# Causal-mask seeding of the attention score banks rebuilt from half-height matmuls, with a second identity and mask pair built on GpSimd

A Trainium2 kernel in raw Bass, reviewed for correctness before it was run.

## The reference

~~~python
import numpy as np
import jax
import jax.numpy as jnp
def _softmax(x, axis=-1):
    return jax.nn.softmax(x, axis=axis)
def _gelu(x):
    return jax.nn.gelu(x, approximate=True)
def _silu(x):
    return jax.nn.silu(x)
def _sigmoid(x):
    return jax.nn.sigmoid(x)
def _layernorm(x, axis=-1, eps=1e-05):
    m = jnp.mean(x, axis=axis, keepdims=True)
    v = jnp.var(x, axis=axis, keepdims=True)
    return (x - m) / jnp.sqrt(v + eps)
def _scatter_add(tgt, idx, src, axis=0):
    return tgt.at[idx].add(src)
def _segment_sum(src, seg, n):
    return jax.ops.segment_sum(src, seg, n)
kernel_name = 'mk_prb_d1_jaxref_r4_1e84d6'
def setup_inputs(seed: int=0):
    np.random.seed(seed)
    _w = jnp.asarray
    def _L0_attn_setup():
        import jax, jax.numpy as jnp
        import numpy as np
        N_HEADS = 16
        HEAD_DIM = 64
        ROPE_THETA = 10000.0
        EPS = 1e-06
        def _rmsnorm(x, w):
            rms = jnp.sqrt(jnp.mean(jnp.square(x), axis=-1, keepdims=True) + EPS)
            return x / rms * w
        def _rope(x, cos, sin):
            x1, x2 = jnp.split(x, 2, axis=-1)
            return jnp.concatenate([x1 * cos - x2 * sin, x1 * sin + x2 * cos], axis=-1)
        key = jax.random.key(seed)
        ks = jax.random.split(key, 3)
        B, T, C = (2, 512, 256)
        x = jax.random.normal(ks[0], (B, T, C), dtype=jnp.float32)
        wqkv = jax.random.normal(ks[1], (3 * N_HEADS * HEAD_DIM, C), dtype=jnp.float32) * C ** (-0.5)
        wo = jax.random.normal(ks[2], (C, N_HEADS * HEAD_DIM), dtype=jnp.float32) * (N_HEADS * HEAD_DIM) ** (-0.5)
        q_norm_w = jnp.ones((HEAD_DIM,), dtype=jnp.float32)
        k_norm_w = jnp.ones((HEAD_DIM,), dtype=jnp.float32)
        return {'x': x, 'wqkv': wqkv, 'wo': wo, 'q_norm_w': q_norm_w, 'k_norm_w': k_norm_w}
    _L0_attn_in = _L0_attn_setup()
    def _L0_ffn_setup():
        import jax, jax.numpy as jnp
        import numpy as np
        B, S, H, E = (2, 2048, 256, 8)
        SCALE = 0.5
        key = jax.random.key(seed)
        k1, k2 = jax.random.split(key)
        x = jax.random.normal(k1, (B, S, H), dtype=jnp.float32)
        gate_w = jax.random.normal(k2, (E, H), dtype=jnp.float32) * 0.02
        coeff = SCALE * (1.0 + 0.05 * jnp.arange(E, dtype=jnp.float32))
        expert_w = coeff[:, None, None] * jnp.eye(H, dtype=jnp.float32)
        return {'x': x, 'gate_w': gate_w, 'expert_w': expert_w}
    _L0_ffn_in = _L0_ffn_setup()
    _d = {'L0_attn_x': _L0_attn_in['x'], 'L0_attn_wqkv': _L0_attn_in['wqkv'], 'L0_attn_wo': _L0_attn_in['wo'], 'L0_attn_q_norm_w': _L0_attn_in['q_norm_w'], 'L0_attn_k_norm_w': _L0_attn_in['k_norm_w'], 'L0_ffn_gate_w': _L0_ffn_in['gate_w'], 'L0_ffn_expert_w': _L0_ffn_in['expert_w']}
    _x0 = _d['L0_attn_x']
    _d['L0_attn_x'] = jax.random.normal(jax.random.fold_in(jax.random.key(seed), 1), (16, 512, 256), dtype=_x0.dtype)
    del _x0
    return _d
def reference(L0_attn_x, L0_attn_wqkv, L0_attn_wo, L0_attn_q_norm_w, L0_attn_k_norm_w, L0_ffn_gate_w, L0_ffn_expert_w):
    def _L0_attn_ref(x, wqkv, wo, q_norm_w, k_norm_w):
        import jax, jax.numpy as jnp
        import numpy as np
        N_HEADS = 16
        HEAD_DIM = 64
        ROPE_THETA = 10000.0
        EPS = 1e-06
        def _rmsnorm(x, w):
            rms = jnp.sqrt(jnp.mean(jnp.square(x), axis=-1, keepdims=True) + EPS)
            return x / rms * w
        def _rope(x, cos, sin):
            x1, x2 = jnp.split(x, 2, axis=-1)
            return jnp.concatenate([x1 * cos - x2 * sin, x1 * sin + x2 * cos], axis=-1)
        B, T, C = x.shape
        H, D = (N_HEADS, HEAD_DIM)
        qkv = jnp.einsum('btc,oc->bto', x, wqkv)
        q, k, v = jnp.split(qkv, 3, axis=-1)
        def to_heads(t):
            return t.reshape(B, T, H, D).transpose(0, 2, 1, 3)
        q, k, v = (to_heads(q), to_heads(k), to_heads(v))
        q = _rmsnorm(q, q_norm_w)
        k = _rmsnorm(k, k_norm_w)
        inv_freq = 1.0 / ROPE_THETA ** (jnp.arange(0, D, 2, dtype=jnp.float32) / D)
        freqs = jnp.arange(T, dtype=jnp.float32)[:, None] * inv_freq
        cos, sin = (jnp.cos(freqs), jnp.sin(freqs))
        q = _rope(q, cos, sin)
        k = _rope(k, cos, sin)
        scale = D ** (-0.5)
        attn = jnp.einsum('bhtd,bhsd->bhts', q, k) * scale
        causal = jnp.tril(jnp.ones((T, T), dtype=bool))
        attn = jnp.where(causal, attn, -jnp.inf)
        attn = jax.nn.softmax(attn.astype(jnp.float32), axis=-1).astype(q.dtype)
        out = jnp.einsum('bhts,bhsd->bhtd', attn, v)
        out = out.transpose(0, 2, 1, 3).reshape(B, T, H * D)
        return jnp.einsum('bte,ce->btc', out, wo)
    def _L0_ffn_ref(x, gate_w, expert_w):
        import jax, jax.numpy as jnp
        import numpy as np
        B, S, H, E = (2, 2048, 256, 8)
        SCALE = 0.5
        scores = jnp.einsum('bsh,eh->bse', x, gate_w)
        chosen = jnp.argmax(scores, axis=-1)
        onehot = jax.nn.one_hot(chosen, gate_w.shape[0], dtype=x.dtype)
        expert_out = jnp.einsum('bsh,efh->bsef', x, expert_w)
        return x + jnp.einsum('bsef,bse->bsf', expert_out, onehot)
    x = L0_attn_x
    xn = _layernorm(x, axis=-1)
    x = x + _L0_attn_ref(xn, L0_attn_wqkv, L0_attn_wo, L0_attn_q_norm_w, L0_attn_k_norm_w) + _L0_ffn_ref(xn, L0_ffn_gate_w, L0_ffn_expert_w)
    return x
_drawn_inputs = setup_inputs
def setup_inputs(seed=0):
    import zlib
    import numpy as np
    out = dict(_drawn_inputs(seed))
    spreads = {'L0_attn_q_norm_w': (1.0, 0.6), 'L0_attn_k_norm_w': (1.0, 0.6)}
    factors = {}
    for name, (base, spread) in spreads.items():
        noise = np.random.default_rng([zlib.crc32(name.encode()), seed]).standard_normal(out[name].shape)
        drawn = base * np.exp(spread * noise) if base else spread * noise
        out[name] = jnp.asarray(drawn.astype(out[name].dtype))
    for name, factor in factors.items():
        out[name] = (out[name] * factor).astype(out[name].dtype)
    return out
~~~

## The kernel before

This version passed the check below.

Parts that the change does not touch are left out, as marked.

~~~python
from contextlib import ExitStack
from functools import lru_cache
import numpy as np
import concourse.bass as bass
from concourse import mybir
from concourse.alu_op_type import AluOpType as ALU
ACT = mybir.ActivationFunctionType
AX = mybir.AxisListType
F32 = mybir.dt.float32
F32R = mybir.dt.float32r
BF16 = mybir.dt.bfloat16
U32 = mybir.dt.uint32
I32 = mybir.dt.int32
P = 128
HEADS = 16
D = 64
HEADS_OF_PAIR = 2
PAIRS = HEADS // HEADS_OF_PAIR
SCALE = D ** -0.5
RMS_EPS = 1e-6
LN_EPS = 1e-5
MASKED = -1e30
TERMS = ((0, 0), (0, 1), (1, 0))
ITEMS = (1, 3, 2, 0)
BANKS = 4
GROUP = 2
DEPTH = 3
LAST = (1, 1, 1, 2, 2, 2, 3, 3, 3, 4, 4, 4, 5, 5, 5)
STATS_PAIR = 4
NORM_PAIR = 5
XT_PAIR = 6
START_PAIR = 1
CHOOSE_PAIR = 7
class Seen:
    def __init__(self, eng):
        self.eng, self.n = eng, {}
    def __call__(self, sem, by=1):
        self.n[sem] = self.n.get(sem, 0) + by
        return self.n[sem]
def block_program(nc, x, wqkv_t, wo_t, norm_w, rope_cos, rope_sin, expert_t, out):
    B, T, C = x.shape
    NT = T // P
    NC = C // P
    E = expert_t.shape[2]
    PW = 2 * D
    U = B * PAIRS
    G = B // GROUP
    GT = GROUP * NT
    NS = GT + E - 1
    assert PW == P and E == PAIRS and C == 2 * P and T == 512 and B % GROUP == 0 and GROUP == 2
    x_rows = x.rearrange("b (t p) c -> b p t c", p=P)
    out_rows = out.rearrange("b (t p) c -> b p t c", p=P)
    with ExitStack() as ctx:
        def sb(name, shape, dt=F32):
            return ctx.enter_context(nc.sbuf_tensor(name, shape, dt))
        def sem(name):
            return ctx.enter_context(nc.semaphore(name))
        w_qkv = sb("w_qkv", [P, 2, NC, E + PAIRS * 3 * PW], F32R)
        w_out = sb("w_out", [P, 2, PAIRS, C], F32R)
        t_cos = sb("t_cos", [P, NT, 2, D])
        t_sin = sb("t_sin", [P, NT, 2, D])
        nw = sb("nw", [P, 2, D])
        ident = sb("ident", [P, P])
        ident_b = sb("ident_b", [P, P], BF16)
        mask_b = sb("mask_b", [P, P], BF16)
        counts_i = sb("counts_i", [P, NS], I32)
        tile_no = sb("tile_no", [P, NS])
        thresholds = sb("thresholds", [P, GT])
        tri_b = sb("tri_b", [P, P], BF16)
        ones_b = sb("ones_b", [P, P], BF16)
        before = sb("before", [P, E, E])
        neg_half = sb("neg_half", [P, 2, 4])
        xin = sb("xin", [P, NT, C])
        xn = sb("xn", [P, GROUP, NT, C])
        acc = sb("acc", [P, 4, NT, C])
        xn_t = sb("xn_t", [P, 2, NC, T], F32R)
        ln_stat = sb("ln_stat", [P, NT, 6])
        ln_mv = sb("ln_mv", [P, NT, 2])
        ln_ve = sb("ln_ve", [P, NT])
        ln_rstd = sb("ln_rstd", [P, NT])
        top = sb("top", [P, NT, 8])
        top_i = sb("top_i", [P, NT, 8], U32)
        chosen = sb("chosen", [P, NT])
        onehot = sb("onehot", [P, GT, E])
        onehot_b = sb("onehot_b", [P, (GT + 1) * E], BF16)
        rank = sb("rank", [P, GT + 1, E])
        filled = sb("filled", [P, E, GT])
        tiles_of_e = sb("tiles_of_e", [P, E])
        earlier = sb("earlier", [P, E, E])
        first_tile = sb("first_tile", [P, E])
        end_tile = sb("end_tile", [P, E])
        passed = sb("passed", [P, NS, E])
        tile_expert = sb("tile_expert", [P, NS])
        tile_expert_i = sb("tile_expert_i", [P, 2, NS], I32)
        slot_of_e = sb("slot_of_e", [P, GT, E])
        slot = sb("slot", [P, GT])
        slot_i = sb("slot_i", [P, 2, GT], U32)
        w_tile = sb("w_tile", [P, DEPTH, 2, NC, C], F32R)
        x_rows_s = sb("x_rows_s", [P, DEPTH, C])
        x_cols_s = sb("x_cols_s", [P, DEPTH, 2, NC, P], F32R)
        y_rows_s = sb("y_rows_s", [P, 2, C])
        y_back = sb("y_back", [P, NT, C])
        scores_g = sb("scores_g", [P, NT, E])
        qk_cos = sb("qk_cos", [P, 2, 2 * PW])
        qk_sin = sb("qk_sin", [P, 2, 2 * PW])
        qk_rot = sb("qk_rot", [P, NT, 2 * PW])
        qk_sq = sb("qk_sq", [P, 2, 4, D + 1])
        ss = sb("ss", [P, NT, 4])
        rms_inv = sb("rms_inv", [P, NT, 4])
        v = sb("v", [P, 3, NT, PW])
        q_t = sb("q_t", [P, 2, T], F32R)
        k_t = sb("k_t", [P, 2, T], F32R)
        prob = sb("prob", [P, 2, sum(range(1, NT + 1)) * P])
        prob_t = sb("prob_t", [P, 2, NT, T])
        neg_max = sb("neg_max", [P, NT, 2])
        row_sum = sb("row_sum", [P, 2, NT, 2])
        sum_inv = sb("sum_inv", [P, NT, 2])
        o_t = sb("o_t", [P, 2, 4, T], F32R)
        w_dram = nc.dram_tensor("w_dram", [E, P, 2, NC, C], F32).ap()
        x_dram = [nc.dram_tensor(f"x_dram{n}", [NS * P, C], F32).ap() for n in range(2)]
        y_dram = [nc.dram_tensor(f"y_dram{n}", [NS * P, C], F32).ap() for n in range(2)]
        ps_s = [ctx.enter_context(nc.psum_tensor(f"ps_s{i}", [P, 2, 512], F32)) for i in range(2)]
        ps_g = [ctx.enter_context(nc.psum_tensor(f"ps_g{i}", [P, 512], F32)) for i in range(BANKS)]
        s_consts_pool = sem("s_consts_pool")
        s_tables = sem("s_tables")
        s_x_first = sem("s_x_first")
        s_w_hi = sem("s_w_hi")
        s_iota_dve = sem("s_iota_dve")
        s_pool_self = sem("s_pool_self")
        s_dve_self = sem("s_dve_self")
        s_masks_pe = sem("s_masks_pe")
        w_loaded = [sem(f"w_loaded{i}") for i in range(6)]
        s_w_free = sem("s_w_free")
        s_x_loaded = sem("s_x_loaded")
        s_x_free = sem("s_x_free")
        s_var_pool = sem("s_var_pool")
        s_rstd_dve = sem("s_rstd_dve")
        s_xn_pe = sem("s_xn_pe")
        s_xt = sem("s_xt")
        s_xt_hi = sem("s_xt_hi")
        s_xt_lo = sem("s_xt_lo")
        s_gate = sem("s_gate")
        s_qkv = sem("s_qkv")
        s_sums = sem("s_sums")
        s_v = sem("s_v")
        s_products = sem("s_products")
# ... lines 147 to 198 left out
        def gate_cols(u):
            return E if pair_of(u) == 0 else 0
        def tile(t):
            return slice(t * P, (t + 1) * P)
        def width(k):
            return (ITEMS[k] + 1) * P
        def turns_x(u):
            return pair_of(u) == XT_PAIR and 0 <= batch_of(u) and batch_of(u) + 1 < B
# ... lines 207 to 218 left out
        def back_in(u):
            for b in range(B):
                g, half = divmod(b, GROUP)
                if u == (U + half if g == G - 1 else g * GROUP * PAIRS + 28 + 3 * half):
                    return b
            return None
        def added_in(u):
            for b in range(B):
                g, half = divmod(b, GROUP)
                if u == (U + 1 + half if g == G - 1 else min(U, g * GROUP * PAIRS + 30 + 3 * half)):
                    return b
            return None
# ... lines 231 to 236 left out
        def narrow(k):
            return ITEMS[k] <= 1
        def pt_parts(k):
            return ((0, 2),) if narrow(k) else ((0, 1), (1, 2))
# ... lines 241 to 283 left out
        def row_parts(b):
            return (slice(0, 2), slice(2, NT)) if b == B - 1 else (slice(0, NT),)
        def scatters(u):
            for n in range(3):
# ... lines 288 to 306 left out
        def back_sem(b):
            return (s_y_last[b % GROUP], 16 * NT) if b >= B - GROUP else (s_y_back[b % 2], NT * loads(b))
        def loads(i, of=2):
            return 16 * (i // of + 1)
        staged = (prob_t[:, :, :, :].rearrange("p a t n -> p (a t n)"), prob[:, :, :].rearrange("p h n -> p (h n)"),
                  acc[:, 0:2, :, :].rearrange("p a t c -> p (a t c)"))
        def weight_chunks():
            stop = (0, E + 3 * PW, E + PAIRS * 3 * PW // 2, E + PAIRS * 3 * PW)
            places = ((0, 0), (0, stop[1]), (0, 2 * stop[1]), (0, stop[1] + stop[2]), (1, 0), (2, 0))
            for n, (to, at) in enumerate(places):
                c, first, last = n % NC, stop[n // NC], stop[n // NC + 1]
                yield w_qkv[:, :, c, first:last], wqkv_t[:, c, first:last], staged[to][:, at:at + last - first]
        wo_raw = acc[:, 2:4, :, :].rearrange("p a t (n c) -> p (a t n) c", c=C)
        we_raw = y_back[:, :, :].rearrange("p (n k) c -> p n k c", n=2)
        @block.sync
        def _(sp):
            sp.dma_start(xin[:, :, :], x_rows[0]).then_inc(s_x_first, 16)
            for n, (dst, src, raw) in enumerate(weight_chunks()):
                if n == 2:
                    for dst, table in ((nw[:, :, :], norm_w), (t_cos[:, :, 0, :], rope_cos), (t_sin[:, :, 0, :], rope_sin)):
                        sp.dma_start(dst, table).then_inc(s_consts_pool, 16)
                sp.dma_start(raw, src).then_inc(w_loaded[n], 16)
            sp.dma_start(wo_raw, wo_t).then_inc(s_wo_loaded, 16)
            sp.wait_ge(s_x_zero, 1)
            for n in range(2):
                sp.dma_start(x_dram[n].rearrange("(s p) c -> p s c", p=P),
                             xn[:, 1, 0:1, :].to_broadcast([P, NS, C])).then_inc(s_zeroed, 16)
            for e in range(2):
                sp.dma_start(we_raw[:, e, :, :], expert_t[:, :, e, :]).then_inc(s_we_loaded[e], 16)
            def fetch(i):
                g, s = divmod(i, NS)
                if i >= DEPTH:
                    sp.wait_ge(s_xs_t, i - DEPTH + 1)
                    sp.wait_ge(s_expert, i - DEPTH + 1)
                sp.wait_ge(s_scattered, 16 * GT * (g + 1))
                sp.dma_start(x_rows_s[:, i % DEPTH, :], x_dram[g % 2][s * P:(s + 1) * P, :])\
                    .then_inc(s_xs_loaded[i % DEPTH], 16)
                sp.wait_ge(s_tiles, g + 1)
                for n in range(2):
                    sp.wait_ge(s_we_stored[n], 16 * E // 2)
                e = sp.value_load(tile_expert_i[0:1, g % 2, s:s + 1], min_val=0, max_val=E - 1)
                sp.dma_start(w_tile[:, i % DEPTH, :, :, :].rearrange("p a c n -> p (a c n)").bitcast(F32),
                             w_dram[bass.ds(e, 1), :, :, :, :].rearrange("e p a c n -> p (e a c n)"))\
                    .then_inc(s_w_tile[i % DEPTH], 16)
            def store(i):
                g, s = divmod(i, NS)
                sp.wait_ge(s_ys, i + 1)
                sp.dma_start(y_dram[g % 2][s * P:(s + 1) * P, :], y_rows_s[:, i % 2, :]).then_inc(s_y_stored[i % 2], 16)
            def unit(u):
                if 0 <= u < E:
                    sp.wait_ge(s_we_split, u + 1)
                    sp.dma_start(w_dram[u], w_tile[:, u % 2, :, :, :].bitcast(F32)).then_inc(s_we_stored[u % 2], 16)
                    if u + 2 < E:
                        sp.dma_start(we_raw[:, u % 2, :, :], expert_t[:, :, u + 2, :]).then_inc(s_we_loaded[u % 2], 16)
                b = batch_of(u)
                if live(u) and pair_of(u) == START_PAIR and b + 1 < B:
                    sp.wait_ge(s_x_free, b + 1)
                    sp.dma_start(xin[:, :, :], x_rows[b + 1]).then_inc(s_x_loaded, 16)
                if u == E + 2:
                    for i in range(DEPTH):
                        fetch(i)
                for i in sorted_tiles(u):
                    store(i)
                    if i + DEPTH < G * NS:
                        fetch(i + DEPTH)
                b = added_in(u)
                if b is not None:
                    for n, rows in enumerate(row_parts(b)):
                        sp.wait_ge(s_y_added, b + 1 + n)
                        sp.dma_start(out_rows[b][:, rows, :], acc[:, b % 4, rows, :]).then_inc(s_out_stored[b % 2], 16)
            for u in units:
                unit(u)
            for n in range(2):
                sp.wait_ge(s_out_stored[n], 16 * (B // 2 + n))
        @block.gpsimd
        def _(pool):
            seen = Seen(pool)
            pool.memset(ident[:, :], 0.0)
            pool.memset(ident_b[:, :], 0.0)
            pool.memset(mask_b[:, :], 0.0)
            pool.memset(tri_b[:, :], 0.0)
            pool.memset(ones_b[:, :], 1.0)
            pool.memset(before[:, :, :], 0.0)
            pool.memset(onehot_b[:, GT * E:], 0.0)
            pool.memset(xn[:, 1, 0, :], 0.0).then_inc(s_x_zero, 1)
            pool.memset(neg_half[:, :, :], -0.5)
            pool.memset(qk_sq[:, :, :, D:D + 1], D * RMS_EPS)
            pool.iota(counts_i[:, :], [[1, NS]], base=0, channel_multiplier=0).then_inc(s_pool_self, 1)
            pool.wait_ge(s_pool_self, seen(s_pool_self))
            for m in (ident, ident_b):
                pool.affine_select(out=m[:, :], in_=m[:, :], compare_op=ALU.not_equal, fill=1.0,
                                   base=0, pattern=[[-1, P]], channel_multiplier=1)
            pool.affine_select(out=mask_b[:, :], in_=mask_b[:, :], compare_op=ALU.is_ge, fill=MASKED,
                               base=0, pattern=[[-1, P]], channel_multiplier=1)
            pool.affine_select(out=tri_b[:, :], in_=tri_b[:, :], compare_op=ALU.is_ge, fill=1.0,
                               base=0, pattern=[[-1, P]], channel_multiplier=1).then_inc(s_masks_pe, 1)
            pool.affine_select(out=before[:, :, :], in_=before[:, :, :], compare_op=ALU.is_ge, fill=1.0,
                               base=0, pattern=[[-1, E], [1, E]], channel_multiplier=0)
            pool.tensor_copy(tile_no[:, :], counts_i[:, :]).then_inc(s_iota_dve, 1)
            def row_deviations(b):
                pool.wait_ge(s_var_pool, b + 1)
                pool.tensor_tensor(ln_rstd[:, :], ln_ve[:, :], neg_half[:, 0, :], ALU.pow).then_inc(s_rstd_dve, 1)
            def rotate(u, t):
                cos, sin, rot = [y.rearrange("p (h two d) -> p h two d", two=2, d=D // 2)
                                 for y in (qk_cos[:, t % 2, :], qk_sin[:, t % 2, :], qk_rot[:, t, :])]
                pool.wait_ge(s_products, NT * u + t + 1)
                for a in range(2):
                    r = pool.tensor_tensor(rot[:, :, a, :], cos[:, :, a, :], sin[:, :, 1 - a, :], ALU.add)
                r.then_inc(s_rot, 1)
            def scale(u, ts):
                pool.wait_ge(s_sums, NT * u + ts[-1] + 1)
                pool.tensor_tensor(rms_inv[:, ts[0]:ts[-1] + 1, :], ss[:, ts[0]:ts[-1] + 1, :], neg_half[:, :, :],
                                   ALU.pow).then_inc(s_pool_self, 1)
                pool.wait_ge(s_pool_self, seen(s_pool_self))
                for t in ts:
                    rot = qk_rot[:, t, :].rearrange("p (n d) -> p n d", d=D)
                    r = pool.tensor_tensor(rot, rot, rms_inv[:, t, :].unsqueeze(2).to_broadcast([P, 4, D]), ALU.mult)
                return r
            def scatter_rows(g, ts):
                pool.wait_ge(s_slots, g + 1)
                if g == 0 and ts.start == 0:
                    pool.wait_ge(s_zeroed, 32)
                for t in ts:
                    pool.indirect_dma_start(x_dram[g % 2], bass.IndirectOffsetOnAxis(ap=slot_i[:, g % 2, t:t + 1], axis=0),
                                            xn[:, t // NT, t % NT, :], None).then_inc(s_scattered, 16)
            def gather_rows(b, ts):
                g, half = divmod(b, GROUP)
                for n in range(2):
                    pool.wait_ge(s_y_stored[n], 16 * ((NS * (g + 1) + 1 - n) // 2))
                if 1 <= b < B - GROUP:
                    pool.wait_ge(s_y_added, b)
                for t in ts:
                    at = slot_i[:, g % 2, half * NT + t:half * NT + t + 1]
                    pool.indirect_dma_start(gathered(b)[:, t, :], None, y_dram[g % 2],
                                            bass.IndirectOffsetOnAxis(ap=at, axis=0)).then_inc(back_sem(b)[0], 16)
            def unit(u):
                if live(u + 1):
                    if u >= 0:
                        pool.wait_ge(s_qk_t, 2 * (u + 1))
                    rotate(u + 1, 0)
                    rotate(u + 1, 1)
                    scale(u + 1, (0, 1))
                    rotate(u + 1, 2)
                    rotate(u + 1, 3)
                    scale(u + 1, (2, 3)).then_inc(s_scaled, 1)
                if live(u) and pair_of(u) == STATS_PAIR and batch_of(u) + 1 < B:
                    row_deviations(batch_of(u) + 1)
                if scatters(u):
                    scatter_rows(*scatters(u))
                for b, ts in gathers(u):
                    gather_rows(b, ts)
            row_deviations(0)
            pool.wait_ge(s_consts_pool, 48)
            pool.tensor_scalar(nw[:, 0, :], nw[:, 0, :], SCALE * D, None, ALU.mult)
            for table in (t_cos, t_sin):
                r = pool.tensor_copy(table[:, :, 1, :], table[:, :, 0, :])
            r.then_inc(s_pool_self, 1)
            pool.wait_ge(s_pool_self, seen(s_pool_self))
            for table in (t_cos, t_sin):
                for t in range(NT):
                    r = pool.tensor_tensor(table[:, t, :, :], table[:, t, :, :], nw[:, :, :], ALU.mult)
            r.then_inc(s_tables, 1)
            for u in units:
                unit(u)
        @block.scalar
        def _(act):
            def take_xt(b):
                for c in range(NC):
                    act.wait_ge(s_xt, NC * b + c + 1)
                    act.activation(xn_t[:, 0, c, :], ps_g[xt_bank(b, c)][:, :], ACT.Copy).then_inc(s_xt_hi, 1)
            def take_qkv(u, t):
                gate = gate_cols(u)
                ps = ps_g[qkv_bank(u, t)][:, gate:]
                n = NT * u + t
                act.wait_ge(s_qkv, n + 1)
# ... lines 482 to 491 left out
            def softmax(u, k):
                i, w, n = ITEMS[k], width(k), NT * u + k
                act.wait_ge(s_max, n + 1)
                if n == 0:
                    act.wait_ge(s_w_free, 6)
                for h in range(HEADS_OF_PAIR):
                    r = act.activation(prob[:, h, prob_at(k):prob_at(k) + w], ps_s[n % 2][:, h, 0:w], ACT.Exp, bias=neg_max[:, i, h:h + 1],
                                       scale=1.0, accum_out=row_sum[:, u % 2, k, h:h + 1])
                    r.then_inc(s_prob, 1)
            def take_pt(u, k):
                i, w = ITEMS[k], width(k)
                if u == 0 and k == 0:
                    act.wait_ge(s_w_free, 4)
                for part, (h0, h1) in enumerate(pt_parts(k)):
                    act.wait_ge(s_pt, pt_count(u, k, part))
                    act.activation(prob_t[:, h0:h1, 0:i + 1, tile(i)],
                                   ps_g[g_bank(u + k // 2, f"pt{k}.{part}")][:, 0:(h1 - h0) * w].rearrange("p (h j q) -> p h j q",
                                                                                                 h=h1 - h0, q=P),
                                   ACT.Copy).then_inc(s_prob_t, 1)
            def scale_probs(u, k):
                n, w = NT * u + k, width(k)
                act.wait_ge(s_inv, 2 * u + k // 2 + 1)
                for h in range(HEADS_OF_PAIR):
                    r = act.activation(prob[:, h, prob_at(k):prob_at(k) + w], prob[:, h, prob_at(k):prob_at(k) + w], ACT.Copy, scale=sum_inv[:, k, h:h + 1])
                r.then_inc(s_narrow, 1)
# ... lines 517 to 583 left out
                act.wait_ge(w_loaded[n], 16)
                act.activation(dst[:, 0, :], raw, ACT.Copy).then_inc(s_w_hi, 1)
            high_weights(0)
            high_weights(1)
            take_xt(0)
            for u in units:
                unit(u)
        @block.tensor
        def _(pe):
            until = [() for _ in range(BANKS)]
            def bank(i, *released):
                for sem, n in until[i]:
                    pe.wait_ge(sem, n)
                until[i] = released
                return ps_g[i]
            def product(ps, lhs, rhs, parts):
                for c in parts:
                    for a, b in TERMS:
                        r = pe.matmul(ps, lhs(a, c), rhs(b, c), start=(c == parts[0] and (a, b) == TERMS[0]),
                                      stop=(c == parts[-1] and (a, b) == TERMS[-1]))
                return r
            def transpose_xn(b):
                pe.wait_ge(s_xn_pe, b + 1)
                for c in range(NC):
                    ps = bank(xt_bank(b, c), (s_xt_lo, NC * b + c + 1))
                    for t in range(NT):
                        r = pe.transpose(ps[:, tile(t)], xn[:, b % GROUP, t, tile(c)], ident[:, :])
                    r.then_inc(s_xt, 1)
            def qkv(u, t):
                b, gate = batch_of(u), gate_cols(u)
                at = E - gate + pair_of(u) * 3 * PW
                if pair_of(u) == 0 and t == 0:
                    pe.wait_ge(s_xt_lo, NC * (b + 1))
                if u in (1, PAIRS // 2) and t == 0:
                    pe.wait_ge(s_w_free, 4 if u == 1 else 6)
                n = NT * u + t
                product(bank(qkv_bank(u, t), (s_products, n + 1))[:, 0:gate + 3 * PW], lambda a, c: xn_t[:, a, c, tile(t)],
                        lambda w, c: w_qkv[:, w, c, at:at + gate + 3 * PW], range(NC)).then_inc(s_qkv, 1)
            def transpose_xs(u, i):
                pe.wait_ge(s_xs_loaded[i % DEPTH], loads(i, DEPTH))
                ps = bank(g_bank(u, f"xs{i}"), (s_xs_lo, i + 1))
                for c in range(NC):
                    r = pe.transpose(ps[:, tile(c)], x_rows_s[:, i % DEPTH, tile(c)], ident[:, :])
                r.then_inc(s_xs_t, 1)
            def expert(u, i):
                pe.wait_ge(s_xs_lo, i + 1)
                pe.wait_ge(s_w_tile[i % DEPTH], loads(i, DEPTH))
                product(bank(g_bank(u, f"ex{i}"), (s_ys, i + 1))[:, 0:C], lambda a, c: x_cols_s[:, i % DEPTH, a, c, :],
                        lambda w, c: w_tile[:, i % DEPTH, w, c, :], range(NC)).then_inc(s_expert, 1)
            def ranks(u):
                g, n = ranks_in(u), (GT + 1) * E
                pe.wait_ge(s_onehot, GROUP * (g + 1))
                ps = bank(g_bank(u, "rank"), (s_rank_taken, g + 1))
                pe.matmul(ps[:, 0:n], tri_b[:, :], onehot_b[:, :], start=True, stop=False, skip_group_check=True)
                for back in range(1, GT + 1):
                    r = pe.matmul(ps[:, back * E:n], ones_b[:, :], onehot_b[:, 0:n - back * E], start=False,
                                  stop=(back == GT), skip_group_check=True)
                r.then_inc(s_rank, 1)
            def project(u):
                group, half = projection(u)
                pe.wait_ge(s_o_lo, 2 * group + 2)
                pe.wait_ge(s_wo_split, pair_of(2 * group) + 2)
                ps = bank(g_bank(u, "proj"), (s_proj_added, u - 2))
                for t in (2 * half, 2 * half + 1):
                    r = product(ps[:, (t % 2) * C:(t % 2 + 1) * C], lambda a, n: o_t[:, a, (2 * group + n) % 4, tile(t)],
                                lambda w, n: w_out[:, w, pair_of(2 * group + n), :], range(2))
                r.then_inc(s_proj, 1)
            def transpose_qk(u):
                pe.wait_ge(s_scaled, u + 1)
                for n in range(2):
                    ps = bank(qk_bank(u, n), (s_qk_lo, 2 * u + n + 1))
                    for t in range(NT):
                        r = pe.transpose(ps[:, tile(t)], qk_rot[:, t, tile(1 - n)], ident[:, :])
                    r.then_inc(s_qk_t, 1)
            def scores(u, k0):
                n0 = NT * u + k0
                if k0 == 0:
                    pe.wait_ge(s_qk_lo, 2 * (u + 1))
                if n0 >= 2:
                    pe.wait_ge(s_prob, 2 * n0)
                for n in (n0, n0 + 1):
                    i = ITEMS[n - NT * u]
                    for h in range(HEADS_OF_PAIR):
                        pe.matmul(ps_s[n % 2][:, h, tile(i)], ident_b[:, :], mask_b[:, :], start=True, stop=False,
                                  skip_group_check=True)
                for n in (n0, n0 + 1):
                    i, w = ITEMS[n - NT * u], width(n - NT * u)
                    for m, (a, b) in enumerate(TERMS):
                        for h in range(HEADS_OF_PAIR):
                            rows = slice(h * D, (h + 1) * D)
                            r = pe.matmul(ps_s[n % 2][:, h, 0:w], q_t[rows, a, tile(i)], k_t[rows, b, 0:w],
                                          start=False, stop=(m == 2), skip_group_check=True)
                    r.then_inc(s_scores, 1)
            def transpose_probs(u, k):
                n = NT * u + k
                pe.wait_ge(s_narrow if narrow(k) else s_wide, 2 * u + k // 2 + 1)
                for part, (h0, h1) in enumerate(pt_parts(k)):
                    ps = bank(g_bank(u + k // 2, f"pt{k}.{part}"), (s_prob_t, pt_count(u, k, part)))
                    for h in range(h0, h1):
                        for j in range(ITEMS[k] + 1):
                            r = pe.transpose(ps[:, tile((h - h0) * (ITEMS[k] + 1) + j)], prob[:, h, prob_at(k) + j * P:prob_at(k) + (j + 1) * P], ident[:, :])
                    r.then_inc(s_pt, 1)
            def values(u):
                pe.wait_ge(s_prob_t, pt_count(u, NT - 1, 0))
                ps = bank(g_bank(u + 1, "o"), (s_o_lo, u + 1))
                for j in range(NT):
                    for h in range(HEADS_OF_PAIR):
                        rows = slice(h * D, (h + 1) * D)
                        r = pe.matmul(ps[rows, j * P:], v[:, u % 3, j, rows], prob_t[:, h, j, j * P:],
                                      start=(j == 0), stop=(j == NT - 1), skip_group_check=True)
                r.then_inc(s_o, 1)
            def unit(u):
                tiles = sorted_tiles(u)
                if live(u):
                    scores(u, 0)
                if live(u - 1):
                    transpose_probs(u - 1, 2)
                    transpose_probs(u - 1, 3)
                for i in tiles[0:2]:
                    transpose_xs(u, i)
                if live(u + 1):
                    qkv(u + 1, 3)
                if live(u - 1):
                    values(u - 1)
                for i in tiles[0:1]:
                    expert(u, i)
                for i in tiles[2:3]:
                    transpose_xs(u, i)
                if live(u):
                    scores(u, 2)
                for i in tiles[1:3]:
                    expert(u, i)
                if turns_x(u):
                    transpose_xn(batch_of(u) + 1)
                if projection(u):
                    project(u)
                if live(u + 1):
                    transpose_qk(u + 1)
                if live(u + 2):
                    qkv(u + 2, 0)
                if live(u):
                    transpose_probs(u, 0)
                if live(u + 2):
                    qkv(u + 2, 1)
                    qkv(u + 2, 2)
                if ranks_in(u) is not None:
                    ranks(u)
                if live(u):
                    transpose_probs(u, 1)
            pe.wait_ge(s_masks_pe, 1)
            transpose_xn(0)
            pe.wait_ge(s_w_free, 2)
            for u in units:
                unit(u)
        @block.vector
        def _(dve):
            seen = Seen(dve)
            def own(r):
                r.then_inc(s_dve_self, 1)
                dve.wait_ge(s_dve_self, seen(s_dve_self))
            def row_stats(b):
                if b >= 1:
                    dve.wait_ge(s_x_loaded, 16 * b)
                for t in range(NT):
                    r = dve.bn_stats(ln_stat[:, t, :], xin[:, t, :])
# ... lines 749 to 772 left out
            def choose(b):
# ... lines 774 to 780 left out
                own(dve.tensor_copy(chosen[:, :], top_i[:, :, 0]))
                at = b % GROUP * NT
                for t in range(NT):
                    r = dve.tensor_scalar(onehot[:, at + t, :], tile_no[:, 0:E], chosen[:, t:t + 1], None, ALU.is_equal)
                own(r)
                dve.tensor_copy(onehot_b[:, at * E:(at + NT) * E], onehot[:, at:at + NT, :].rearrange("p t e -> p (t e)"))\
                    .then_inc(s_onehot, 1)
            def take_rank(u):
# ... lines 789 to 805 left out
            def find_tiles(g):
                own(dve.tensor_tensor(end_tile[:, :], first_tile[:, :], tiles_of_e[:, :], ALU.add))
                own(dve.tensor_tensor(passed[:, :, :], tile_no[:, :].unsqueeze(2).to_broadcast([P, NS, E]),
                                      end_tile[:, :].unsqueeze(1).to_broadcast([P, NS, E]), ALU.is_ge))
                own(dve.tensor_reduce(tile_expert[:, :], passed[:, :, :], AX.X, ALU.add))
                own(dve.tensor_scalar(tile_expert[:, :], tile_expert[:, :], float(E - 1), None, ALU.min))
                dve.tensor_copy(tile_expert_i[:, g % 2, :], tile_expert[:, :]).then_inc(s_tiles, 1)
            def take_xs(u, i):
                dve.wait_ge(s_xs_hi, i + 1)
                dve.tensor_tensor(x_cols_s[:, i % DEPTH, 1, :, :].rearrange("p c t -> p (c t)"),
                                  ps_g[g_bank(u, f"xs{i}")][:, 0:C],
                                  x_cols_s[:, i % DEPTH, 0, :, :].rearrange("p c t -> p (c t)").bitcast(F32), ALU.subtract)\
                    .then_inc(s_xs_lo, 1)
            def add_experts(b, rows):
                dve.wait_ge(*back_sem(b))
                dve.wait_ge(s_proj_added, PAIRS * b + (PAIRS if rows.stop == NT else PAIRS - 1))
                dve.tensor_tensor(acc[:, b % 4, rows, :], acc[:, b % 4, rows, :], gathered(b)[:, rows, :], ALU.add)\
                    .then_inc(s_y_added, 1)
            def split_weights(n):
# ... lines 825 to 845 left out
            def row_max(u, k):
                i, w = ITEMS[k], width(k)
                dve.wait_ge(s_scores, NT * u + k + 1)
                dve.tensor_reduce(neg_max[:, i, :], ps_s[(NT * u + k) % 2][:, :, 0:w], AX.X, ALU.max, negate=True).then_inc(s_max, 1)
            def scale_probs(u, k0):
                dve.wait_ge(s_prob, 2 * (NT * u + k0 + 2))
                dve.reciprocal(sum_inv[:, k0:k0 + 2, :], row_sum[:, u % 2, k0:k0 + 2, :]).then_inc(s_inv, 1)
                dve.wait_ge(s_inv, 2 * u + k0 // 2 + 1)
                for k in (k0, k0 + 1):
                    if not narrow(k):
                        n, w = NT * u + k, width(k)
                        for h in range(HEADS_OF_PAIR):
                            r = dve.tensor_scalar(prob[:, h, prob_at(k):prob_at(k) + w], prob[:, h, prob_at(k):prob_at(k) + w], sum_inv[:, k, h:h + 1], None,
                                                  ALU.mult)
# ... lines 860 to 864 left out
            def take_projection(u):
                group, half = projection(u)
                b, i = batch_of(2 * group), g_bank(u, "proj")
                rows = slice(2 * half, 2 * half + 2)
                dve.wait_ge(s_proj, u - 2)
                if u >= 5:
                    dve.wait_ge(s_proj_added, u - 4)
                dve.tensor_tensor(acc[:, b % 4, rows, :], ps_g[i][:, :].rearrange("p (t c) -> p t c", c=C),
                                  acc[:, b % 4, rows, :], ALU.add).then_inc(s_proj_added, 1)
            def unit(u):
                tiles = sorted_tiles(u)
# ... lines 876 to 915 left out
                if b is not None:
                    for rows in row_parts(b):
                        add_experts(b, rows)
                if live(u + 1):
                    take_qk(u + 1)
# ... lines 921 to 947 left out
            for u in units:
                unit(u)
def rope_tables(T, half):
    f = np.float32
    expo = (np.arange(0, 2 * half, 2, dtype=f) / f(2 * half)).astype(np.float64)
    inv = (1.0 / (10000.0 ** expo).astype(f).astype(np.float64)).astype(f)
    ang = (np.arange(T, dtype=f)[:, None] * inv).astype(np.float64)
    return np.cos(ang).astype(f), np.sin(ang).astype(f)
def kernel(**inputs):
# ... lines 957 to 959 left out
    B, T, C = x.shape
# ... lines 961 to 977 left out
    arrays = {f"in_{k}": np.ascontiguousarray(a) for k, a in arrays.items()}
    nc = bacc.Bacc("TRN2", target_bir_lowering=False, num_devices=1)
    args = [nc.dram_tensor(k, a.shape, mybir.dt.from_np(a.dtype), kind="ExternalInput").ap() for k, a in arrays.items()]
    args.append(nc.dram_tensor("out", x.shape, F32, kind="ExternalOutput").ap())
# ... lines 982 to 985 left out
~~~

## The change

The causal mask enters each score bank through an identity matmul over all 128 contraction rows. The change cuts it into 64-row matmuls, so that the two heads of a pair occupy opposite row halves of the PE array and can overlap. `ident_x` and `mask_x` hold the same identity and mask with their partition halves exchanged, which lets head 1 start from the upper rows while head 0 starts from the lower ones. The second half covers only the right 64 columns, because the lower-left quarter of a diagonal tile is never masked.

~~~diff
--- before.py
+++ after.py
@@ -62,8 +62,10 @@
         nw = sb("nw", [P, 2, D])
         ident = sb("ident", [P, P])
         ident_b = sb("ident_b", [P, P], BF16)
         mask_b = sb("mask_b", [P, P], BF16)
+        ident_x = sb("ident_x", [P, P], BF16)
+        mask_x = sb("mask_x", [P, P], BF16)
         counts_i = sb("counts_i", [P, NS], I32)
         tile_no = sb("tile_no", [P, NS])
         thresholds = sb("thresholds", [P, GT])
         tri_b = sb("tri_b", [P, P], BF16)
@@ -383,8 +385,10 @@
             seen = Seen(pool)
             pool.memset(ident[:, :], 0.0)
             pool.memset(ident_b[:, :], 0.0)
             pool.memset(mask_b[:, :], 0.0)
+            pool.memset(ident_x[:, :], 0.0)
+            pool.memset(mask_x[:, :], 0.0)
             pool.memset(tri_b[:, :], 0.0)
             pool.memset(ones_b[:, :], 1.0)
             pool.memset(before[:, :, :], 0.0)
             pool.memset(onehot_b[:, GT * E:], 0.0)
@@ -397,8 +401,13 @@
                 pool.affine_select(out=m[:, :], in_=m[:, :], compare_op=ALU.not_equal, fill=1.0,
                                    base=0, pattern=[[-1, P]], channel_multiplier=1)
             pool.affine_select(out=mask_b[:, :], in_=mask_b[:, :], compare_op=ALU.is_ge, fill=MASKED,
                                base=0, pattern=[[-1, P]], channel_multiplier=1)
+            for rows, first in ((slice(0, D), D), (slice(D, P), 0)):
+                pool.affine_select(out=ident_x[rows, :], in_=ident_x[rows, :], compare_op=ALU.not_equal, fill=1.0,
+                                   base=first, pattern=[[-1, P]], channel_multiplier=1)
+                pool.affine_select(out=mask_x[rows, :], in_=mask_x[rows, :], compare_op=ALU.is_ge, fill=MASKED,
+                                   base=first, pattern=[[-1, P]], channel_multiplier=1)
             pool.affine_select(out=tri_b[:, :], in_=tri_b[:, :], compare_op=ALU.is_ge, fill=1.0,
                                base=0, pattern=[[-1, P]], channel_multiplier=1).then_inc(s_masks_pe, 1)
             pool.affine_select(out=before[:, :, :], in_=before[:, :, :], compare_op=ALU.is_ge, fill=1.0,
                                base=0, pattern=[[-1, E], [1, E]], channel_multiplier=0)
@@ -660,13 +669,16 @@
                 if k0 == 0:
                     pe.wait_ge(s_qk_lo, 2 * (u + 1))
                 if n0 >= 2:
                     pe.wait_ge(s_prob, 2 * n0)
-                for n in (n0, n0 + 1):
-                    i = ITEMS[n - NT * u]
-                    for h in range(HEADS_OF_PAIR):
-                        pe.matmul(ps_s[n % 2][:, h, tile(i)], ident_b[:, :], mask_b[:, :], start=True, stop=False,
-                                  skip_group_check=True)
+                for half in range(2):
+                    for n in (n0, n0 + 1):
+                        at = ITEMS[n - NT * u] * P
+                        for h in range(HEADS_OF_PAIR):
+                            ident_h, mask_h = ((ident_b, mask_b), (ident_x, mask_x))[h]
+                            rows = slice((h ^ half) * D, (h ^ half) * D + D)
+                            pe.matmul(ps_s[n % 2][:, h, at + half * D:at + P], ident_h[rows, :], mask_h[rows, half * D:P],
+                                      start=(half == 0), stop=False, skip_group_check=True)
                 for n in (n0, n0 + 1):
                     i, w = ITEMS[n - NT * u], width(n - NT * u)
                     for m, (a, b) in enumerate(TERMS):
                         for h in range(HEADS_OF_PAIR):
~~~

## The check

The check is the build for the chip, then a run in the instruction-level simulator with its race detector on. The run must end, and the outputs must be finite and agree with the reference within bounds. The ways it can end:

A. it passes
B. a data race: two accesses to the same memory (SBUF, PSUM or DRAM) that nothing orders, a PSUM bank conflict among them
C. a semaphore race: a wait that different increments can meet, or an increment or clear that is not ordered with a wait and can change what the wait sees
D. deadlock or hang: instructions wait on each other for ever, whether the build finds the cycle, the simulator stops, or the run times out
E. NaN or inf turns up in an output or on the way
F. wrong values: finite, but they differ from the reference by more than the check allows
G. a read of memory that was never written or still holds another tile's data, or an access out of bounds
H. the build refuses the kernel: no space, an operand or instruction that the hardware rules do not allow, or a check of the builder such as low-precision accumulation
I. the chip stops the program with an error

## The review, before the run

**Mask algebra.** Each matmul gives out[q, j] = sum over k of ident[k, q] * mask[k, j].
- Head 0, half 0: rows 0–63 of `ident_b` and `mask_b` put mask[q, 0:128] on q < 64 and zero on q >= 64.
- Head 0, half 1: rows 64–127 add mask[q, 64:128] on q >= 64 and zero on q < 64.
- The skipped block, q >= 64 with j < 64, has q >= j and is zero in the old mask too.
- Head 1, half 0: `(1 ^ 0) * D` selects rows 64–127, built with `first = 0`. There `ident_x[64+p, p] = 1` and `mask_x[64+p, j]` is masked when p < j, which serves q = p.
- Head 1, half 1: rows 0–63, built with `first = D`. There `ident_x[p, p+64] = 1` and the mask condition is p + 64 < j, which serves q = p + 64.

All four cases agree with the old mask. The zero products from -1e30 are signed zeros, so no NaN or inf arises.

**Partition index in `affine_select`.** The head 1 case needs `channel_multiplier` to count from the first partition of the slice. If it counted absolute partitions, rows 64–127 of `ident_x` would be a plain identity. Half 0 would then seed the wrong query rows and the values would be wrong. No line shown settles this. Both bases are consistent with a slice-relative count, and the Trainium skill's VectorE operand-state page describes engine channels as counted from the start partition, though for VectorE. This place deserves the least trust.

**PSUM bits.** `ps_s[i]` is [128, 2, 512] fp32, so each head has its own bank. Half 0 runs `start=True` with M = 128 over the whole 128-column tile. It clears only that head's bank and sets the bits on all four quadrants. Half 1 uses `start=False` on columns `at + D:at + P`, whose bits are set, so it adds. The score matmuls then add on the diagonal tile and overwrite elsewhere in 0:w, as before. Output and moving widths agree: 128 for half 0 and 64 for half 1.

**Two row tiles into one bank.** The Trainium skill's PSUM page warns that writes from different row tiles into one bank and quadrant can collide. Call the two score tensors A and B. The issue order is lo A0, hi A1, lo B0, hi B1, hi A0, lo A1, hi B0, lo B1, then the scores lo A0 and hi A1. Hi A0 queues behind two 128-column matmuls on the upper rows, while lo A0 streams only 128 columns. The first score matmul, lo A0, queues behind lo A1 and lo B1, 128 columns in all, while hi A0 needs 64. Same-bank writers are therefore spaced apart. They also follow PE program order, on which the accumulation already relied.

**Ordering of the new tables.** Both memsets precede the iota's `then_inc(s_pool_self, 1)`, and the selects follow its wait, so cross-core reads on GpSimd are covered. The new selects precede the `tri_b` select that carries `then_inc(s_masks_pe, 1)`. That select spans all 128 partitions, so every core has finished its earlier share. PE waits `s_masks_pe >= 1` before any unit. Nothing rewrites the tables.

**Reuse of score banks.** `pe.wait_ge(s_prob, 2 * n0)` still precedes the first write to both tensors, and `s_qk_lo` is unchanged. No increment was added or removed; `s_scores` still rises once per item.

**Operand rules.** K = 64 at partition 0 or 64 with M = 128 is already the shape of `q_t[rows, a, tile(i)]`. Stationary and moving operands share `rows`. `skip_group_check=True` remains.

**Space.** The visible SBUF tensors sum to about 207,500 bytes per partition before the change. The two new tables add 512, for about 208,000. The Trainium skill's SBUF page gives roughly 208 KiB usable, or 212,992 bytes, which leaves about 4.9 KB for alignment padding.

**Names.** `rows`, `half` and `at` are local, and `rows` is reassigned before the score matmuls use it.

Chances: A 83%, B 5%, C 1%, D 1%, E 1%, F 5%, G 1%, H 2%, I 1%.

Forecast: A

## The result

The version failed with a data race.

~~~text
RaceCondition: Serialization hazard (Pool instruction with Q7 core 4 reading SBUF partitions 64-79 then Pool instruction with Q7 core 0 reading SBUF partitions 64-79): the earlier instruction is Pool instruction #21 and engine Pool is only synchronized with Pool instructions through #18 when the current instruction issues; two Q7 cores both reading, or both writing, the same 16 SBUF partitions at the same time can corrupt data and hang the Pool engine (seen on trn2 hardware). Make the Pool engine wait for the earlier instruction's completion before it issues the current one.
Earlier instruction:
I-2932 :  PL TensorScalarAffineSelect out=[dt.bfloat16@mask_b_set:[[128, 128], [1, 128]]] in=[R[Pool_val_-246811958_2933], dt.bfloat16@mask_b_set:[[128, 128], [1, 128]]] base=0 pattern=[[-1, 128]] channel_multiplier=1 compare_op=AluOpType.is_ge fill_value=nan 
Current instruction:
I-2941 :  PL TensorScalarAffineSelect out=[dt.bfloat16@ident_x_set+8192:[[128, 64], [1, 128]]] in=[R[Pool_val_1065353216_2942], dt.bfloat16@ident_x_set+8192:[[128, 64], [1, 128]]] base=0 pattern=[[-1, 128]] channel_multiplier=1 compare_op=AluOpType.not_equal fill_value=nan 
~~~

## The repair

A later version passed the same check. Against the failing version:

~~~diff
--- before.py
+++ after.py
@@ -396,23 +396,29 @@
             pool.memset(neg_half[:, :, :], -0.5)
             pool.memset(qk_sq[:, :, :, D:D + 1], D * RMS_EPS)
             pool.iota(counts_i[:, :], [[1, NS]], base=0, channel_multiplier=0).then_inc(s_pool_self, 1)
             pool.wait_ge(s_pool_self, seen(s_pool_self))
             for m in (ident, ident_b):
                 pool.affine_select(out=m[:, :], in_=m[:, :], compare_op=ALU.not_equal, fill=1.0,
                                    base=0, pattern=[[-1, P]], channel_multiplier=1)
             pool.affine_select(out=mask_b[:, :], in_=mask_b[:, :], compare_op=ALU.is_ge, fill=MASKED,
                                base=0, pattern=[[-1, P]], channel_multiplier=1)
-            for rows, first in ((slice(0, D), D), (slice(D, P), 0)):
-                pool.affine_select(out=ident_x[rows, :], in_=ident_x[rows, :], compare_op=ALU.not_equal, fill=1.0,
-                                   base=first, pattern=[[-1, P]], channel_multiplier=1)
-                pool.affine_select(out=mask_x[rows, :], in_=mask_x[rows, :], compare_op=ALU.is_ge, fill=MASKED,
-                                   base=first, pattern=[[-1, P]], channel_multiplier=1)
+            pool.affine_select(out=ident_x[:, 0:D], in_=ident_x[:, 0:D], compare_op=ALU.not_equal, fill=1.0,
+                               base=-D, pattern=[[-1, D]], channel_multiplier=1)
+            pool.affine_select(out=ident_x[:, D:P], in_=ident_x[:, D:P], compare_op=ALU.not_equal, fill=1.0,
+                               base=0, pattern=[[-1, D]], channel_multiplier=1)
+            pool.affine_select(out=mask_x[:, 0:D], in_=mask_x[:, 0:D], compare_op=ALU.is_ge, fill=MASKED,
+                               base=-D, pattern=[[-1, D]], channel_multiplier=1)
+            pool.affine_select(out=mask_x[:, D:P], in_=mask_x[:, D:P], compare_op=ALU.is_ge, fill=MASKED,
+                               base=0, pattern=[[-1, D]], channel_multiplier=1).then_inc(s_pool_self, 1)
+            pool.wait_ge(s_pool_self, seen(s_pool_self))
+            pool.affine_select(out=mask_x[:, D:P], in_=mask_x[:, D:P], compare_op=ALU.is_ge, fill=MASKED,
+                               base=D - 1, pattern=[[0, D]], channel_multiplier=-1)
             pool.affine_select(out=tri_b[:, :], in_=tri_b[:, :], compare_op=ALU.is_ge, fill=1.0,
                                base=0, pattern=[[-1, P]], channel_multiplier=1).then_inc(s_masks_pe, 1)
             pool.affine_select(out=before[:, :, :], in_=before[:, :, :], compare_op=ALU.is_ge, fill=1.0,
                                base=0, pattern=[[-1, E], [1, E]], channel_multiplier=0)
             pool.tensor_copy(tile_no[:, :], counts_i[:, :]).then_inc(s_iota_dve, 1)
             def row_deviations(b):
                 pool.wait_ge(s_var_pool, b + 1)
                 pool.tensor_tensor(ln_rstd[:, :], ln_ve[:, :], neg_half[:, 0, :], ALU.pow).then_inc(s_rstd_dve, 1)
             def rotate(u, t):
@@ -668,20 +674,20 @@
                 n0 = NT * u + k0
                 if k0 == 0:
                     pe.wait_ge(s_qk_lo, 2 * (u + 1))
                 if n0 >= 2:
                     pe.wait_ge(s_prob, 2 * n0)
                 for half in range(2):
                     for n in (n0, n0 + 1):
                         at = ITEMS[n - NT * u] * P
                         for h in range(HEADS_OF_PAIR):
-                            ident_h, mask_h = ((ident_b, mask_b), (ident_x, mask_x))[h]
-                            rows = slice((h ^ half) * D, (h ^ half) * D + D)
+                            ident_h, mask_h = (ident_b, mask_b) if h == half else (ident_x, mask_x)
+                            rows = slice(h * D, (h + 1) * D)
                             pe.matmul(ps_s[n % 2][:, h, at + half * D:at + P], ident_h[rows, :], mask_h[rows, half * D:P],
                                       start=(half == 0), stop=False, skip_group_check=True)
                 for n in (n0, n0 + 1):
                     i, w = ITEMS[n - NT * u], width(n - NT * u)
                     for m, (a, b) in enumerate(TERMS):
                         for h in range(HEADS_OF_PAIR):
                             rows = slice(h * D, (h + 1) * D)
                             r = pe.matmul(ps_s[n % 2][:, h, 0:w], q_t[rows, a, tile(i)], k_t[rows, b, 0:w],
                                           start=False, stop=(m == 2), skip_group_check=True)
~~~

## Which parts matter

Each of these was run through the same check:

- only the part of the repair at lines 405 to 409 (from `for rows, first in ((slice(0, D), D), (slice(D, P), 0)):`) of the failing version: failed with a data race ("PsumBankConflict: PSUM bank conflict (core 0): PE WRITE(ps_s0) and the earlier PE WRITE(ps_s0) both use PSUM bank 0, partitions 0-31, and nothing orders them: the earlier instruction is PE instruction #59 and engine PE is only synchronized with PE instructions through #40. PSUM collision: two Tensor Engine matmuls from different row tiles (stationary operands at SBUF partitions 0 and 64, tiling mode 64x128) write the same PSUM bank quadrant (partitions 0-127 and 0-127) without ordering. The PE array runs different row tiles of one tiling mode concurrentl")
- only the part of the repair at lines 677 to 678 (from `ident_h, mask_h = ((ident_b, mask_b), (ident_x, mask_x))[h]`) of the failing version: failed with a data race, as before

## Why

**First fault: Pool cores.** The new loop selects half the partitions at a time: `for rows, first in ((slice(0, D), D), (slice(D, P), 0)):`. Its second trip has `rows = slice(64, 128)` and `first = 0`.

The tool's current instruction is that trip's `ident_x` select. Its operand is `ident_x_set+8192`, which is 64 rows of 128 elements, with 64 partitions, `base=0` and `compare_op=AluOpType.not_equal`. The number in its register name, 1065353216, is the bit pattern of 1.0.

The earlier instruction is the full-height select on `mask_b`. There core 4 serves partitions 64-79. In the half-height select that starts at partition 64, the message puts core 0 on partitions 64-79. By the tool's account the cores are therefore dealt out from the instruction's start partition.

The last wait before both is `pool.wait_ge(s_pool_self, seen(s_pool_self))`, after the iota. Then follow the selects on `ident`, `ident_b` and `mask_b`, with no wait. This fits "only synchronized with Pool instructions through #18" against #21. Core 0 can run ahead while core 4 is still in the `mask_b` select, so two cores may read the same 16 partitions.

The two selects touch different tensors. The hazard lies in the partitions, not in any shared bytes. The first trip starts at partition 0, where cores and partitions keep the full-height pairing.

**Second fault: row tiles.** It was hidden behind the first. `rows = slice((h ^ half) * D, (h ^ half) * D + D)` changes the row half between the two seed matmuls, while the destination `ps_s[n % 2][:, h, ...]` stays in the same bank. For head 0, half 0 uses partitions 0–63 and half 1 uses 64–127; head 1 does the reverse. The score matmuls then use `slice(h * D, (h + 1) * D)`. So one bank is written from both row tiles, with no wait between.

**What the part runs decide.** With only the repair of the Pool selects, the check goes on to "PsumBankConflict", naming row tiles at SBUF partitions 0 and 64 in mode 64x128. With only the change of `ident_h, mask_h` and `rows`, the check still fails with a data race; its text is not printed beyond "as before". Both parts are needed.

**Why the repair cures it.** The selects are cut by columns, `ident_x[:, 0:D]` and `ident_x[:, D:P]`, over all 128 partitions, so each core keeps the same partitions throughout. The tables are unchanged wherever they are read. `mask_x[0:64, 0:64]` is now masked, but half 1 reads only `mask_h[rows, half * D:P]`, and half 0 takes rows 64–127 of `mask_x`. The extra select with `base=D - 1` fills rows 64–127 of the right columns, which head 1's half 0 needs.

In the matmuls, `rows = slice(h * D, (h + 1) * D)` ties head h to one row half. The choice `h == half` picks straight or exchanged tables instead. Every 64-row writer of a bank now comes from the same row tile. Both parts remove the hazard instead of hiding it.

**Not settled.** The added increment and wait order the second write of `mask_x[:, D:P]`; whether the check demands them was not run. A Pool wait in place of the column split, as the message suggests, was not run. Which of the bank's writers was PE instruction #59 is not shown. No run compares the failing version's values.

## On a chip

Harm is likely in kind: the tool's text says that two Pool cores reading the same partitions "can corrupt data and hang the Pool engine (seen on trn2 hardware)". For the second fault, the PSUM page cited in the review reports error 1004 when different row tiles write one bank and quadrant with four or more fp32 columns per matmul, and the seed matmuls write 64 or 128. Whether the instructions would really overlap in this kernel on a chip was not run.

## The review in hindsight

The review missed both faults. On Pool it wrote "so cross-core reads on GpSimd are covered". The wait after the iota does cover reads of what the memsets wrote, and the step from the `tri_b` select to PE was right too. But the review looked only for a core reading what another had written, and did not ask which core serves which partitions in a half-height select. It had itself raised counting from the start partition, but only for `channel_multiplier`, and did not carry the question over to the cores.

The clue was on the page. `ident_x[rows, :]` and `mask_x[rows, :]` are the only Pool operands shown that start off partition 0, and they stand among full-height selects with no wait between. The review had no statement of the read-against-read rule to rest on; the uneven start was the thing to distrust.

On PSUM it came close. It cited the row-tile warning, then closed it with "Same-bank writers are therefore spaced apart. They also follow PE program order, on which the accumulation already relied." Estimated spacing is not ordering. The older code did rely on program order, but not between different 64-row tiles in one bank: its mask matmul used all 128 rows, and each head's score matmuls kept to one half. Reading `(h ^ half)` beside the fixed destination head `h` shows two row tiles in one bank. That was the place to distrust most, and the review gave B 5%.

## What to carry to other kernels

When a Pool instruction covers only part of the partitions and starts off partition 0, work out which core serves which partitions and compare with the neighbouring Pool instructions. Two cores both reading, or both writing, the same 16 partitions need a wait even when the tensors differ; cutting by columns at full height keeps each core on the same partitions as in other instructions that start at partition 0.

When a matmul is split into row tiles, list for each PSUM bank the start partition and height of every stationary operand that writes it. If two of the same height and tiling mode that write the same bank quadrant start at different partitions, neither program order nor an estimate of timing is enough; keep each bank with one row tile, or put a wait or an explicit drain between the two.
